# A change to a kernel

A Trainium2 kernel in raw Bass. Each change is traced through the code before it is run; then its result is given, and at the end why.

## The inputs

From the reference program:

~~~python
kernel_name = 'mk_conv_preact_d2_conv_nchw512_r2_ba38c7'
~~~

The reference program's inputs, by name, type and shape:

~~~text
x: float32 [4, 256, 32, 32]
L0_conv_ln_w: float32 [256]
L0_conv_ln_b: float32 [256]
L0_conv_q_w: float32 [256, 256]
L0_conv_k_w: float32 [256, 256]
L0_conv_v_w: float32 [256, 256]
L0_conv_o_w: float32 [256, 256]
L0_conv_W1: float32 [8, 32, 32]
L0_conv_b1: float32 [8, 1, 32]
L0_conv_ttt_ln_w: float32 [8, 32]
L0_conv_ttt_ln_b: float32 [8, 32]
L0_conv_lr_w: float32 [8, 1, 256]
L0_conv_lr_b: float32 [8, 1, 1]
L0_conv_tok_idx_delta: float32 [16]
L0_conv_post_w: float32 [256]
L0_conv_post_b: float32 [256]
L1_conv_W: float32 [256, 281]
L1_conv_bias: float32 [256]
~~~

## The kernel

This version passes the check below. Parts that the changes do not touch are left out, as marked.

~~~python
from contextlib import ExitStack
import numpy as np
import concourse.bass as bass
from concourse import mybir
F32 = mybir.dt.float32
ALU = mybir.AluOpType
ACT = mybir.ActivationFunctionType
AX = mybir.AxisListType
ds = bass.ds
P = 128
B, C, H, W_ = 4, 256, 32, 32
N = H * W_
NT = B * N
J = C // P
NH, HD, CS = 8, 32, 16
NC = N // CS
E = 2
BLK = 512
NBLK = NT // BLK
PER = N // BLK
GROUP = 8
KS = 5
S = KS * KS
PAD = KS // 2
RB = 4
NRB = H // RB
XW = W_ + 2 * PAD
EPS_GN, EPS_LN, EPS_IN, EPS_NORM = 1e-5, 1e-5, 1e-6, 1e-6
CONST = dict(ident=P, mean_c=P, mean_g=P, chunk_ones=P, emask=E, emask_k=E, causal=E * CS, inv_t=CS,
             shift_on=7, shift_off=7, spread=8 * E * HD)
PARAM = dict(ln_w=J, ln_b=J, post_w=J, post_b=J, conv_b=J, g=E, bb=E, g_row=HD, b1_row=HD,
             delta=CS, lr_b=1, w1=J * HD)
def columns(widths):
    at, out = 0, {}
    for name, w in widths.items():
        out[name] = (at, w)
        at += w
    return out, at
CONST_AT, NCONST = columns(CONST)
PARAM_AT, NPARAM = columns(PARAM)
def build(nc, x, out, wq, wk, wv, wo, wlr, wx, ws, params, consts, rope):
    ctx = ExitStack()
    with ctx:
        def sb(name, shape):
            return ctx.enter_context(nc.sbuf_tensor(name, shape, F32))
        def sem(name):
            return ctx.enter_context(nc.semaphore(name))
        X = sb("X", [P, J, NT])
        KP = sb("KP", [P, J, NT])
        QP = sb("QP", [P, J, NT])
        TK = sb("TK", [P, J, 2, NT])
        TT, KN = TK[:, :, 0, :], TK[:, :, 1, :]
        par = sb("par", [P, NPARAM])
        small = sb("small", [P, 512])
        lrh = sb("lrh", [P, NC, B])
        wsm = sb("wsm", [P, J, C])
        work = sb("work", [P, 7712])
        def pcol(name, i=0, n=1, rows=P):
            at = PARAM_AT[name][0] + i
            return par[0:rows, at:at + n]
        used = [0]
        def scol(n):
            used[0] += n
            assert used[0] <= 512
            return small[:, used[0] - n:used[0]]
# ... lines 66 to 69 left out
        amask = scol(E * CS)
        upd_mask = scol(E)
        w0 = scol(J * HD)
        b0 = scol(HD)
        stat = scol(J * B * 2 * 6)
        mv = scol(J * B * 2)
        gm = scol(J * B * 2)
        gdev = scol(J * B)
        tok = scol(CS)
        one = scol(1)
        sqrt_warm = scol(1)
        counts = []
        def value(eng, v):
            if isinstance(v, int):
                return v
            r = eng.alloc_register(f"count{len(counts)}")
            counts.append(r)
            eng.reg_mov(r, v)
            return eng.snap(r, min_val=1, max_val=1 << 12)
        class Carve:
            def __init__(self):
                self.at = 0
            def __call__(self, *dims):
                n = int(np.prod(dims))
                v = work[:, self.at:self.at + n]
                self.at += n
                assert self.at <= work.shape[1], self.at
                if len(dims) == 1:
                    return v
                names = "abcdef"[:len(dims)]
                return v.rearrange(f"p ({' '.join(names)}) -> p {' '.join(names)}",
                                   **dict(zip(names, dims)))
        PS = ctx.enter_context(nc.psum_tensor("PS", [P, 8, BLK], F32))
        cst = sb("cst", [P, NCONST])
        ones_blk = sb("ones_blk", [P, P])
        mask2 = sb("mask2", [P, B * 2 * E * CS])
        pick = sb("pick", [P, 4, P])
        def ccol(name, i=0, n=None, rows=P):
            at, w = CONST_AT[name]
            n = w - i if n is None else n
            return cst[0:rows, at + i:at + i + n]
        ident, mean_c, mean_g = ccol("ident"), ccol("mean_c"), ccol("mean_g")
        def group_norm(block, src, tag, extra_vector=None, extra_loads=None, have_stats=False):
            s_bn, s_mv, s_g1, s_gc, s_dev, s_g2, s_var, s_sd, s_r, s_a = (
                sem(f"{tag}_{n}") for n in ("bn", "mv", "g1", "gc", "dev", "g2", "var", "sd", "r", "a"))
            s_in = [sem(f"{tag}_in{b}") for b in range(B)]
            s_par = sem(f"{tag}_par")
            st = stat.rearrange("p (b h j s) -> p b h j s", b=B, h=PER, s=6)
            @block.sync
            def _(sp):
                if extra_loads:
                    extra_loads(sp, s_in, s_par)
            @block.vector
            def _(dve):
                for b in range(0 if have_stats else B):
                    for j in range(J):
                        if extra_loads:
                            dve.wait_ge(s_in[b], 16)
                        for h in range(PER):
                            nc.vector.bn_stats(
                                st[:, b, h, j, :],
                                src[:, j, b * N + h * BLK:b * N + (h + 1) * BLK]).then_inc(s_bn, 1)
                    if b == 0 and extra_vector:
                        extra_vector(dve, s_par)
                if not have_stats:
                    dve.wait_ge(s_bn, B * J * PER)
                for k in range(B * J):
                    nc.vector.bn_aggr(mv[:, 2 * k:2 * k + 2], st[:, k // J, :, k % J, :]).then_inc(s_mv, 1)
                dve.wait_ge(s_g1, 1)
                nc.vector.tensor_copy(gm, PS[:, 0, 0:2 * B * J]).then_inc(s_gc, 1)
                dve.wait_ge(s_gc, 1)
                dve.wait_ge(s_mv, B * J)
                m2 = mv.rearrange("p (k t) -> p k t", t=2)
                g2 = gm.rearrange("p (k t) -> p k t", t=2)
                nc.vector.tensor_tensor(gdev, m2[:, :, 0], g2[:, :, 0], ALU.subtract).then_inc(s_dev, 1)
                dve.wait_ge(s_dev, 1)
                nc.vector.tensor_tensor(gdev, gdev, gdev, ALU.mult).then_inc(s_dev, 1)
                dve.wait_ge(s_g2, 1)
                nc.vector.tensor_tensor(gdev, PS[:, 1, 0:B * J], g2[:, :, 1], ALU.add).then_inc(s_var, 1)
                dve.wait_ge(s_sd, 1)
                nc.vector.reciprocal(gn_a, gn_a).then_inc(s_r, 1)
                dve.wait_ge(s_r, 1)
                nc.vector.scalar_tensor_tensor(gn_c, g2[:, :, 0], -1.0, gn_a, ALU.mult, ALU.mult
                                               ).then_inc(s_a, 1)
            @block.tensor
            def _(pe):
                if extra_loads:
                    pe.wait_ge(s_par, 32)
                pe.wait_ge(s_mv, B * J)
                nc.tensor.matmul(PS[:, 0, 0:2 * B * J], mean_g, mv, start=True, stop=True).then_inc(s_g1, 1)
                pe.wait_ge(s_dev, 2)
                nc.tensor.matmul(PS[:, 1, 0:B * J], mean_g, gdev, start=True, stop=True).then_inc(s_g2, 1)
            @block.scalar
            def _(act):
                if extra_loads:
                    act.wait_ge(s_k0, 3)
                    nc.scalar.activation(sqrt_warm, eps5, ACT.Sqrt)
                act.wait_ge(s_var, 1)
                nc.scalar.activation(gn_a, gdev, ACT.Sqrt, bias=eps5).then_inc(s_sd, 1)
# ... lines 169 to 171 left out
        sq = carve(J, BLK)
        sd = carve(P)
        kc, ksw = carve(2, BLK), carve(2, BLK)
        wkv = carve(J, 2 * C)
        wl = carve(J, HD)
        sum_x, sum_sq = carve(BLK), carve(BLK)
        wvw = wsm
        lrt = sb("lrt", [P, 8 * B * NH])
        s_k0 = sem("s_k0")
        s_pick = sem("pick_rows")
        s_wl0 = sem("wl_zero")
        s_w, s_rt, s_sp2 = sem("s_w"), sem("ropetab"), sem("spread_table")
        FIRST = CONST_AT["spread"][0]
# ... lines 185 to 198 left out
        with nc.Block() as block:
# ... lines 200 to 202 left out
                def link(ins):
                    n[0] += 1
                    ins.then_inc(s_d, 1)
                    dve.wait_ge(s_d, n[0])
                dve.wait_ge(s_par, 32)
                nc.vector.tensor_scalar(neg_g, pcol("g", 0, E), -1.0, None, ALU.mult).then_inc(s_d, 1)
                nc.vector.tensor_tensor(bbg, pcol("bb", 0, E), pcol("g", 0, E), ALU.mult).then_inc(s_d, 1)
                nc.vector.tensor_tensor(g2row, pcol("g_row", 0, HD), pcol("g_row", 0, HD), ALU.mult
                                        ).then_inc(s_d, 1)
                n[0] = 3
                link(nc.vector.tensor_tensor(tok, ccol("inv_t"), pcol("delta", 0, CS), ALU.add))
                link(nc.vector.tensor_scalar(tok, tok, 0.0, None, ALU.max))
                link(nc.vector.tensor_tensor(
                    amask.rearrange("p (e t) -> p e t", e=E),
                    ccol("causal").rearrange("p (e t) -> p e t", e=E),
                    tok.unsqueeze(1).broadcast_to([P, E, CS]), ALU.mult))
                link(nc.vector.tensor_scalar(amask, amask, -1.0, None, ALU.mult))
                link(nc.vector.tensor_scalar(upd_mask, ccol("emask"), tok[:, CS - 1:CS], -1.0,
                                             ALU.mult, ALU.mult))
                link(nc.vector.tensor_scalar(ones_blk[:, :], ccol("chunk_ones"), tok[:, CS - 1:CS], -1.0,
                                             ALU.mult, ALU.mult))
                w1 = pcol("w1", 0, J * HD).rearrange("p (j d) -> p j d", d=HD)
                link(nc.vector.tensor_reduce(gdev[:, 0:J], w1, AX.X, ALU.add))
                link(nc.vector.tensor_reduce(gdev[:, J:J + 1], pcol("b1_row", 0, HD), AX.X, ALU.add))
                link(nc.vector.scalar_tensor_tensor(
                    w0.rearrange("p (j d) -> p j d", d=HD),
                    gdev[:, 0:J].unsqueeze(2).broadcast_to([P, J, HD]), -1.0 / HD, w1, ALU.mult, ALU.add))
                link(nc.vector.scalar_tensor_tensor(
                    b0, gdev[:, J:J + 1].broadcast_to([P, HD]), -1.0 / HD, pcol("b1_row", 0, HD),
                    ALU.mult, ALU.add))
            @block.gpsimd
            def _(pool):
                pool.memset(eps5, EPS_GN).then_inc(s_k0, 1)
                pool.memset(eps6, EPS_IN).then_inc(s_k0, 1)
                pool.memset(one, 1.0).then_inc(s_k0, 1)
                pool.memset(wl, 0.0).then_inc(s_wl0, 1)
                pool.memset(pick[:, :, :], 0.0).then_inc(s_pick, 1)
                pool.wait_ge(s_pick, 1)
                for g in range(4):
                    pool.memset(pick[HD * g:HD * g + 1, g, :], 1.0).then_inc(s_pick, 1)
            group_norm(block, X, "gn1", derive, first_loads)
        swap = [(i + HD // 2) % HD for i in range(HD)]
        def blk_of(t, i):
            return t[:, ds(i * BLK, BLK)]
        def has(i, n):
            return not isinstance(i, int) or i + n < NBLK
        def layer_norm(tag, src, sq, sd, eps, w, b, scale, spread_bank, ready=None, sums=None, at=None):
            q = {n: sem(f"{tag}_{n}") for n in ("in", "mean", "xc", "sq", "var", "sd", "rs", "wide", "xh", "xn", "add",
                                               "addsq")}
            def tile(i, j):
                return src[:, j, ds((i if at is None else at[i]) * BLK, BLK)]
            def act_a(act, i):
                for j in range(J):
                    scale(act, i, j).then_inc(q["in"], 1)
            def pool_sum(pool, i, first):
                mean, there = value(pool, i + 0), value(pool, i * J + J)
                pool.wait_ge(s_k0, 2)
                pool.wait_ge(q["in"], there)
                if not first:
                    pool.wait_ge(q["mean"], mean)
                nc.gpsimd.tensor_tensor(sums[0], tile(i, 0), tile(i, 1), ALU.add).then_inc(q["add"], 1)
            def pool_sum_squares(pool, i, first):
                var, there = value(pool, i + 0), value(pool, i * J + J)
                pool.wait_ge(s_k0, 2)
                pool.wait_ge(q["sq"], there)
                if not first:
                    pool.wait_ge(q["var"], var)
                nc.gpsimd.tensor_tensor(sums[1], sq[:, 0, :], sq[:, 1, :], ALU.add).then_inc(q["addsq"], 1)
            def pe_mean(pe, i, first):
                if not first:
                    pe.wait_ge(q["xc"], i * J)
                if sums:
                    pe.wait_ge(q["add"], i + 1)
                    nc.tensor.matmul(PS[:, 0, :], mean_c, sums[0], start=True, stop=True
                                     ).then_inc(q["mean"], 1)
                    return
                pe.wait_ge(ready or q["in"], i * J + J)
                for j in range(J):
                    m = nc.tensor.matmul(PS[:, 0, :], mean_c, tile(i, j), start=(j == 0), stop=(j == J - 1))
                m.then_inc(q["mean"], 1)
            def dve_center(dve, i):
                dve.wait_ge(q["mean"], i + 1)
                for j in range(J):
                    nc.vector.tensor_tensor(tile(i, j), tile(i, j), PS[:, 0, :], ALU.subtract
                                            ).then_inc(q["xc"], 1)
            def act_square(act, i, first):
                if not first:
                    act.wait_ge(q["addsq" if sums else "var"], i + 0)
                for j in range(J):
                    act.wait_ge(s_k0, 2)
                    act.wait_ge(q["xc"], i * J + j + 1)
                    nc.scalar.activation(sq[:, j, :], tile(i, j), ACT.Square).then_inc(q["sq"], 1)
            def pe_var(pe, i, first):
                if not first:
                    pe.wait_ge(q["xh"], i * J)
                if sums:
                    pe.wait_ge(q["addsq"], i + 1)
                else:
                    pe.wait_ge(q["sq"], i * J + J)
                parts = (sums[1],) if sums else (sq[:, 0, :], sq[:, 1, :])
                for k, v in enumerate(parts):
                    for g in range(4):
                        m = nc.tensor.matmul(PS[HD * g:HD * g + HD, 1, 0:P], mean_c[:, 0:HD],
                                             v[:, g * P:(g + 1) * P], start=(k == 0),
                                             stop=(k == len(parts) - 1), skip_group_check=True)
                m.then_inc(q["var"], 1)
            def act_sd(act, i, first):
                act.wait_ge(q["var"], i + 1)
                if not first:
                    act.wait_ge(q["wide"], i + 0)
                nc.scalar.activation(sd, PS[:, 1, 0:P], ACT.Sqrt, bias=eps).then_inc(q["sd"], 1)
            def dve_invert(dve, i):
                dve.wait_ge(q["sd"], i + 1)
                nc.vector.reciprocal(sd, sd).then_inc(q["rs"], 1)
            def pe_widen(pe, i, first):
                if first:
                    pe.wait_ge(s_pick, 5)
                pe.wait_ge(q["rs"], i + 1)
                if not first:
                    pe.wait_ge(q["xh"], i * J)
                for g in range(4):
                    m = nc.tensor.matmul(PS[:, spread_bank, g * P:(g + 1) * P], pick[:, g, :], sd,
                                         start=True, stop=True, skip_group_check=True)
                m.then_inc(q["wide"], 1)
            def dve_scale(dve, i):
                dve.wait_ge(q["wide"], i + 1)
                for j in range(J):
                    nc.vector.tensor_tensor(tile(i, j), tile(i, j), PS[:, spread_bank, :], ALU.mult
                                            ).then_inc(q["xh"], 1)
            def act_affine(act, i):
                for j in range(J):
                    act.wait_ge(s_k0, 2)
                    act.wait_ge(q["xh"], i * J + j + 1)
                    nc.scalar.activation(tile(i, j), tile(i, j), ACT.Identity, scale=pcol(w, j),
                                         bias=pcol(b, j)).then_inc(q["xn"], 1)
            return q, tile, act_a, pe_mean, dve_center, act_square, pe_var, act_sd, dve_invert, pe_widen, dve_scale, \
                act_affine, pool_sum, pool_sum_squares
        ga8 = sb("ga8", [P, 2, J, NBLK])
        def spread_gn(dve, s):
            for k, src in enumerate((gn_a, gn_c)):
                for j in range(J):
                    nc.vector.tensor_copy(
                        ga8[:, k, j, :].rearrange("p (b h) -> p b h", h=PER),
                        src.rearrange("p (b j) -> p b j", j=J)[:, :, j].unsqueeze(2).broadcast_to([P, B, PER])
                    ).then_inc(s, 1)
        s_sp, s_qperm = sem("gn_spread"), sem("qperm")
        with nc.Block() as block:
            q1, xt, act_a, pe_mean, dve_center, act_square, pe_var, act_sd, dve_invert, pe_widen, dve_scale, \
                act_affine, pool_sum, pool_sum_squares = \
                layer_norm("ln1", X, sq, sd, eps5, "ln_w", "ln_b",
                           lambda act, i, j: nc.scalar.activation(
                               X[:, j, ds(i * BLK, BLK)], X[:, j, ds(i * BLK, BLK)], ACT.Identity,
                               scale=ga8[:, 0, j, ds(i, 1)], bias=ga8[:, 1, j, ds(i, 1)]),
                           1, sums=(sum_x, sum_sq))
            s_proj, s_kc, s_ksw, s_ksin, s_rope, s_tt, s_lr, s_kperm, s_ttf, s_tr, s_sig, s_spread, s_lrh = (
                sem(n) for n in ("proj", "kc", "ksw", "ksin", "rope", "tt", "lr", "kperm", "ttf", "lr_tr", "sig",
                                 "lr_spread", "lr_h"))
            NPJ = 7
            def rate_rows(i):
                if isinstance(i, int) and i == 0:
                    return lrt[:, 0:P]
                return X[:, 0, ds((i - 1) * BLK, P)]
            @block.sync
            def _(sp):
                def permute(i, first):
                    if not first:
                        sp.wait_ge(s_kperm, i * 128)
                    sp.wait_ge(s_rope, i * 2 * J + J)
                    for k in range(J):
                        for a2 in range(2):
                            for e in range(E):
                                a = 2 * k + a2
                                r = 2 * HD * a2 + HD * e
                                sp.dma_start(KN[HD * a:HD * a + HD, e, ds(i * BLK, BLK)],
                                             KP[r:r + HD, k, ds(i * BLK, BLK)]).then_inc(s_kperm, 16)
# ... lines 378 to 381 left out
                sp.wait_ge(s_sp2, 16)
            @block.tensor
            def _(pe):
                pe.wait_ge(s_w, 64)
                def proj(i, m, first):
                    if m < 2 * J:
                        lhs = lambda j: wkv[:, j, m * P:(m + 1) * P]
                    else:
                        lhs = lambda j: wvw[:, j, (m - 2 * J) * P:(m - 2 * J + 1) * P]
                    if not first:
                        if m < 2 * J:
                            pe.wait_ge(s_ksw, (i - 1) * (2 * J) + m + 1)
                        else:
                            pe.wait_ge(s_tt, (i - 1) * J + m - 2 * J + 1)
                        if m == 0:
                            pe.wait_ge(s_lr, i + 0)
                    for j in range(J):
                        mm = nc.tensor.matmul(PS[:, 2 + m, :], lhs(j), xt(i, j), start=(j == 0), stop=(j == J - 1))
                    mm.then_inc(s_proj, 1)
                def rates(i):
                    pe.wait_ge(s_ksw, value(pe, i * (2 * J) + 1))
                    for j in range(J):
                        for g in range(4):
                            mm = nc.tensor.matmul(PS[HD * g:HD * g + HD, 2, 0:P], wl[:, j, :],
                                                  xt(i, j)[:, g * P:(g + 1) * P], start=(j == 0),
                                                  stop=(j == J - 1), skip_group_check=True)
                    mm.then_inc(s_proj, 1)
                def body(i, first):
# ... lines 410 to 428 left out
                pe.wait_ge(s_lr, NBLK)
                pe.wait_ge(q1["xh"], NBLK * J)
                for i in range(NBLK):
                    tr = nc.tensor.transpose(PS[:, 1 + i // 4, (i % 4) * P:(i % 4 + 1) * P], rate_rows(i), ident)
                tr.then_inc(s_tr, 1)
                pe.wait_ge(s_sig, 2)
                pe.wait_ge(s_sp2, 16)
                pe.wait_ge(q1["xc"], NBLK * J)
                for n in range(8):
                    for e in range(E):
                        for a in range(4):
                            mm = nc.tensor.matmul(
                                PS[HD * a:HD * a + HD, 0, n * 8 * B:(n + 1) * 8 * B],
                                ccol("spread", (n * E + e) * HD, HD),
# ... lines 443 to 447 left out
                def rope_in(i, m, first):
                    t = m % 2
                    dve.wait_ge(s_proj, i * NPJ + m + 1)
                    if not (first and m < 2):
                        dve.wait_ge(s_rope, i * (2 * J) + m - 1)
                    h = ds((i % PER) * BLK, BLK)
                    nc.vector.tensor_tensor(kc[:, t, :], PS[:, 2 + m, :], cosT[:, h], ALU.mult).then_inc(s_kc, 1)
                    nc.vector.stream_shuffle(ksw[:, t, :], PS[:, 2 + m, :], swap).then_inc(s_ksw, 1)
                def finish_target(i):
                    dve.wait_ge(s_kperm, i * 128 + 128)
                    for j in range(J):
                        dve.wait_ge(s_tt, i * J + j + 1)
                        nc.vector.scalar_tensor_tensor(TT[:, j, ds(i * BLK, BLK)], KN[:, j, ds(i * BLK, BLK)],
                                                       pcol("g", j), TT[:, j, ds(i * BLK, BLK)],
                                                       ALU.mult, ALU.add).then_inc(s_ttf, 1)
                def body(i, first):
                    if has(i, 2):
                        dve_center(dve, i + 2)
                    if has(i, 1):
                        dve_invert(dve, i + 1)
                    for m in range(2 * J):
                        rope_in(i, m, first)
                        if m == J - 1 and has(i, 1):
                            dve_scale(dve, i + 1)
                    if not first:
                        finish_target(i - 1)
# ... lines 474 to 494 left out
            def _(pool):
                def rope_out(i, m):
                    t = m % 2
                    dst = (KP if m < J else QP)[:, m % J, ds(i * BLK, BLK)]
                    h = ds((i % PER) * BLK, BLK)
                    done = value(pool, i * (2 * J) + (m + 1))
                    pool.wait_ge(s_rt, 32)
                    pool.wait_ge(s_ksw, done)
                    nc.gpsimd.tensor_tensor(ksw[:, t, :], ksw[:, t, :], sinT[:, h], ALU.mult).then_inc(s_ksin, 1)
                    pool.wait_ge(s_rt, 32)
                    pool.wait_ge(s_ksin, done)
                    nc.gpsimd.tensor_tensor(dst, ksw[:, t, :], kc[:, t, :], ALU.add).then_inc(s_rope, 1)
                def body(i):
                    if has(i, 3):
                        pool_sum(pool, i + 3, False)
                    if has(i, 2):
                        pool_sum_squares(pool, i + 2, False)
                    for m in range(2 * J):
                        rope_out(i, m)
# ... lines 514 to 525 left out
                def v_out(i, j):
                    act.wait_ge(s_proj, i * NPJ + 2 * J + j + 2)
                    nc.scalar.activation(TT[:, j, ds(i * BLK, BLK)], PS[:, 2 + 2 * J + j, :], ACT.Identity,
                                         scale=neg_g[:, j:j + 1], bias=bbg[:, j:j + 1]).then_inc(s_tt, 1)
                def lr_out(i):
                    act.wait_ge(s_proj, i * NPJ + 2 * J + 1)
                    nc.scalar.activation(rate_rows(i), PS[:, 2, 0:P], ACT.Identity, bias=pcol("lr_b")
                                         ).then_inc(s_lr, 1)
                def body(i):
                    if has(i, 1):
                        act_sd(act, i + 1, False)
                    if has(i, 3):
                        act_a(act, i + 3)
                    if has(i, 2):
                        act_square(act, i + 2, False)
                    if has(i, 1):
                        act_affine(act, i + 1)
                    lr_out(i)
                    for j in range(J):
                        v_out(i, j)
# ... lines 546 to 567 left out
        R = [carve(J, B, HD + 2 * CS) for _ in range(2)]
        TKH = [carve(2, B, HD) for _ in range(2)]
        KHX = [carve(B, E, HD) for _ in range(2)]
        S1 = [carve(B * 2, CS) for _ in range(2)]
        AM = [carve(B, 2, E, CS) for _ in range(2)]
        Bs = [carve(B, HD) for _ in range(2)]
        Z1, ZC, PZ, TS, SQ, YL, YC, WX = (carve(B, HD) for _ in range(8))
        YY = carve(2, B, HD)
        GL = [carve(B, HD) for _ in range(2)]
        ZQ = [carve(B, HD) for _ in range(2)]
        SQQ, ZN, ZT = (carve(B, HD) for _ in range(3))
# ... lines 579 to 582 left out
        sums, cc = carve(2 * B), carve(2, B)
        def bc(v, n=HD):
            return v.unsqueeze(2).broadcast_to([P, v.shape[1], n])
        WB, BB, ZB, QB = 0, 2, (3, 4), (5, 6)
        ZW = HD + 2 * CS
        sq, sd = carve(J, BLK), carve(P)
        spare = KP[:, :, :].rearrange("p j n -> p (j n)")[:, 3 * J * (H + 2 * PAD) * W_:]
        wxt = spare[:, 0:J * C].rearrange("p (j c) -> p j c", j=J)
# ... lines 591 to 593 left out
        ORDER = [i * PER + h for h in range(PER) for i in range(B)]
        s_xr = [sem(f"xr{b}") for b in range(B)]
        def gain(act, i, j):
            return nc.scalar.activation(blk_of(TT[:, j, :], ORDER[i]), blk_of(TT[:, j, :], ORDER[i]), ACT.Identity,
                                        scale=pcol("g", j), bias=pcol("bb", j))
        q2, ot, act_a, pe_mean, dve_center, act_square, pe_var, act_sd, dve_invert, pe_widen, \
            dve_scale, act_affine, _, _ = \
            layer_norm("ln2", TT, sq, sd, eps6, "post_w", "post_b", gain,
                       4, ready=s_pre, at=ORDER)
        with nc.Block() as block:
            names = ("init wcopy bcopy kt2 qt2 qr kr tkh khx base qbase corr s1 am z p sq ss sz zc v sd r ts y yp m u u2 "
                     "yl c w yc gl upd attn zq sqq ssq sdq rq zn zt ot").split()
            q = {n: sem(f"scan_{n}") for n in names}
            def chunk(t, c):
                return t.rearrange("p j (b n) -> p (j b) n", b=B)[:, :, ds(c * CS, CS)]
            def past(c, n):
                return c >= n if isinstance(c, int) else n <= 4
            def run_chunks(eng, body):
                for c in range(4):
                    body(c, c % 2)
                with eng.Fori(2, NC // 2 - 2) as pair:
                    c = pair * 2
                    body(c, 0)
                    body(c + 1, 1)
                for c in range(NC - 4, NC):
                    body(c, c % 2)
            GAIN_AT, PRE_AT = NC // 2 + 8, NC - 8
            is_last = lambda c: isinstance(c, int) and c == NC - 1
            near_end = lambda c: isinstance(c, int) and c >= NC - 2
            @block.tensor
            def _(pe):
                for k in range(J):
                    nc.tensor.matmul(PS[:, WB + k, 0:B * HD].rearrange("p (b d) -> p b d", b=B), ident,
                                     w0[:, k * HD:(k + 1) * HD].unsqueeze(1).broadcast_to([P, B, HD]),
                                     start=True, stop=True, skip_group_check=True)
                nc.tensor.matmul(PS[:, BB, 0:B * HD].rearrange("p (b d) -> p b d", b=B), ident,
                                 b0.unsqueeze(1).broadcast_to([P, B, HD]), start=True, stop=True,
                                 skip_group_check=True).then_inc(q["init"], 1)
                def base(n, p, ready, state):
                    pe.wait_ge(q["init"], 1)
                    pe.wait_ge(q["kt2"], ready)
                    pe.wait_ge(q["qr"], ready)
                    pe.wait_ge(q["kr"], min(n + 1, NC - 1) if isinstance(n, int) else ready)
                    pe.wait_ge(q["wcopy"], state)
                    for b in range(B):
                        for k in range(J):
                            for a2 in range(2):
                                r, a = 2 * HD * a2, 2 * k + a2
                                mm = nc.tensor.matmul(
                                    PS[HD * a:HD * a + HD, ZB[p], b * ZW:b * ZW + ZW],
                                    KT2[p][r:r + 64, k * B + b, :, :].rearrange("p e t -> p (e t)"),
                                    R[p][r:r + 64, k, b, :], start=(b == 0), stop=False,
                                    skip_group_check=True)
                    mm.then_inc(q["base"], 1)
                def grads(width, bank, p, part):
                    for b in range(B):
                        for a in range(4):
                            mm = nc.tensor.matmul(PS[HD * a:HD * a + HD, bank, b * width:b * width + HD],
                                                  AM[p][HD * a:HD * a + HD, b, part, :, :].rearrange(
                                                      "p e t -> p (e t)"),
                                                  GL[p][HD * a:HD * a + HD, b, :],
                                                  start=False, stop=True, skip_group_check=True)
                    return mm
                def update(p):
                    for b in range(B):
                        for a in range(4):
                            k, a2 = divmod(a, 2)
                            nc.tensor.matmul(PS[2 * HD * a2:2 * HD * a2 + 2 * HD, WB + k, b * HD:b * HD + HD],
                                             KHX[p][HD * a:HD * a + HD, b, :, :].rearrange("p e d -> p (e d)"),
                                             GL[p][HD * a:HD * a + HD, b, :],
                                             start=False, stop=True, skip_group_check=True)
                    for a in range(4):
                        rows = slice(HD * a, HD * a + HD)
                        mm = nc.tensor.matmul(PS[rows, BB, 0:B * HD], ones_blk[rows, rows],
                                              GL[p][rows, :, :].rearrange("p b d -> p (b d)"),
                                              start=False, stop=True, skip_group_check=True)
                    mm.then_inc(q["upd"], 1)
                def body(c, p):
                    o = 1 - p
                    done, now, nxt = value(pe, c), value(pe, c + 1), value(pe, c + 2)
                    before = value(pe, c - 1) if past(c, 2) else None
                    if past(c, 1):
                        pe.wait_ge(q["init"], 1)
# ... lines 677 to 684 left out
                        grads(HD, QB[o], o, 0).then_inc(q["attn"], 1)
                    else:
                        base(0, 0, 1, 1)
                    if not is_last(c):
# ... lines 689 to 694 left out
                    for b in range(B):
                        for k in range(J):
                            for a2 in range(2):
                                r, a = 2 * HD * a2, 2 * k + a2
                                mm = nc.tensor.matmul(
                                    PS[HD * a:HD * a + HD, QB[p], b * HD:b * HD + HD],
                                    QT2[p][r:r + 64, k * B + b, :, :].rearrange("p e t -> p (e t)"),
                                    R[o][r:r + 64, k, b, 0:HD], start=(b == 0), stop=False,
                                    skip_group_check=True)
                    mm.then_inc(q["qbase"], 1)
                run_chunks(pe, body)
# ... lines 706 to 709 left out
                def project(i, first):
# ... lines 711 to 715 left out
                    for m in range(J):
# ... lines 717 to 720 left out
                        for j in range(J):
                            mm = nc.tensor.matmul(PS[:, 2 + m, :], wsm[:, j, m * P:(m + 1) * P], ot(i, j),
                                                  start=(j == 0), stop=(j == J - 1))
                        mm.then_inc(s_o, 1)
# ... lines 725 to 732 left out
            def _(dve):
                def rows_of(c, p):
                    if past(c, 2):
                        dve.wait_ge(q["khx"], c - 1)
                    nc.vector.transpose(
                        TKH[p].rearrange("p s b d -> p (s b d)"),
                        TK[:, :, :, :].rearrange("p e s (b n) -> p (s b) e n", b=B)[:, :, :, ds(c * CS, CS)]
                    ).then_inc(q["tkh"], 1)
                def out_rows(c, p):
                    dve.wait_ge(q["attn"], c + 1)
                    if past(c, 2):
                        dve.wait_ge(q["zn"], c - 1)
                    nc.vector.tensor_tensor(ZQ[p], PS[:, QB[p], 0:B * HD].rearrange("p (b d) -> p b d", b=B),
                                            Bs[p], ALU.add).then_inc(q["zq"], 1)
                def out_var(c):
                    dve.wait_ge(q["sqq"], c + 1)
                    nc.vector.tensor_reduce(ssq, SQQ, AX.X, ALU.add).then_inc(q["ssq"], 1)
                def out_r(c):
                    dve.wait_ge(q["sdq"], c + 1)
                    o = 1 - c % 2
                    nc.vector.reciprocal(sdq[o], sdq[o]).then_inc(q["rq"], 1)
                def out_turn(c):
                    dve.wait_ge(q["zn"], c + 1)
                    nc.vector.transpose(ZT.rearrange("p b d -> p (b d)"), ZN.rearrange("p b d -> p (b d)")
                                        ).then_inc(q["zt"], 1)
                def body(c, p):
                    zb = PS[:, ZB[p], 0:B * ZW].rearrange("p (b n) -> p b n", b=B)[:, :, 0:HD]
                    if past(c, 1):
                        dve.wait_ge(q["corr"], c + 0)
                    else:
                        dve.wait_ge(q["s1"], 1)
                    dve.wait_ge(q["bcopy"], max(c, 1) if isinstance(c, int) else c + 0)
                    nc.vector.tensor_tensor(Z1, zb, Bs[1 - p] if past(c, 1) else Bs[0], ALU.add
                                            ).then_inc(q["z"], 1)
                    dve.wait_ge(q["z"], c + 1)
# ... lines 768 to 777 left out
                    if past(c, 4):
                        out_turn(c - 4)
                    dve.wait_ge(q["sd"], c + 1)
                    dve.wait_ge(q["tkh"], c + 1)
                    nc.vector.tensor_tensor(TS, TKH[p][:, 0, :, :], bc(sd1), ALU.mult).then_inc(q["ts"], 1)
                    dve.wait_ge(q["v"], c + 1)
                    if past(c, 3):
                        dve.wait_ge(q["sdq"], c - 2)
                        nc.vector.reciprocal(vq[p], vq[p]).then_inc(q["r"], 1)
                    else:
                        nc.vector.reciprocal(var1[p], var1[p]).then_inc(q["r"], 1)
                    dve.wait_ge(q["ts"], c + 1)
# ... lines 790 to 834 left out
                def statistics(i):
                    for m in range(J):
                        dve.wait_ge(s_x1, i * J + m + 1)
                        nc.vector.bn_stats(
                            stat.rearrange("p (k s) -> p k s", s=6)[:, ORDER[i] * J + m, :],
                            blk_of(KN[:, m, :], ORDER[i])).then_inc(s_st2, 1)
# ... lines 841 to 854 left out
                def blocks(c, p):
                    if past(c, 2):
                        pool.wait_ge(q["base"], c - 1)
                    nc.gpsimd.tensor_tensor(
                        KT2[p], chunk(KP, c).unsqueeze(2).broadcast_to([P, J * B, E, CS]),
                        ccol("emask_k").unsqueeze(1).unsqueeze(3).broadcast_to([P, J * B, E, CS]),
                        ALU.mult).then_inc(q["kt2"], 1)
                def queries(c, p):
                    if past(c, 2):
                        pool.wait_ge(q["base"], c - 1)
                    nc.gpsimd.tensor_copy(R[p].rearrange("p k b n -> p (k b) n")[:, :, HD:HD + CS],
                                          chunk(QP, c)).then_inc(q["qr"], 1)
                def masks(c, p):
                    pool.wait_ge(q["s1"], c + 1)
                    if past(c, 2):
                        pool.wait_ge(q["attn"], c - 1)
                    nc.gpsimd.tensor_tensor(
                        AM[p].rearrange("p b s e t -> p (b s) e t"),
                        S1[p].unsqueeze(2).broadcast_to([P, 2 * B, E, CS]),
                        mask2.rearrange("p (k e t) -> p k e t", e=E, t=CS), ALU.mult).then_inc(q["am"], 1)
                def out_norm(c, p):
                    if past(c, 1):
                        pool.wait_ge(q["zt"], c + 0)
                    nc.gpsimd.tensor_tensor(ZN, ZQ[p], bc(sdq[1 - p]), ALU.mult).then_inc(q["zn"], 1)
# ... lines 879 to 902 left out
                def pre(i):
                    for j in range(J):
                        pool.wait_ge(q2["in"], i * J + j + 1)
                        pool.wait_ge(s_qperm, 16 * 2 * J * E)
                        nc.gpsimd.tensor_tensor(blk_of(TT[:, j, :], ORDER[i]), blk_of(TT[:, j, :], ORDER[i]),
                                                blk_of(X[:, j, :], ORDER[i]), ALU.add).then_inc(s_pre, 1)
                def residual(i):
                    pool.wait_ge(s_xr[ORDER[i] // PER], 16)
                    for m in range(J):
                        pool.wait_ge(s_oc, i * J + m + 1)
                        nc.gpsimd.tensor_tensor(blk_of(KN[:, m, :], ORDER[i]), blk_of(X[:, m, :], ORDER[i]),
                                                blk_of(KN[:, m, :], ORDER[i]), ALU.add).then_inc(s_x1, 1)
# ... lines 915 to 929 left out
            def _(act):
                wb = PS[:, WB:WB + J, 0:B * HD].rearrange("p k (b d) -> p k b d", b=B)
                def state_w(p):
                    for k in range(J):
                        w = nc.scalar.activation(R[p][:, k, :, 0:HD], wb[:, k, :, :], ACT.Copy)
                    return w
                def state_b(p):
                    nc.scalar.activation(Bs[p], PS[:, BB, 0:B * HD].rearrange("p (b d) -> p b d", b=B),
                                         ACT.Copy).then_inc(q["bcopy"], 1)
                def khx(c, p):
                    act.wait_ge(q["tkh"], c + 1)
                    for e in range(E):
                        kx = nc.scalar.activation(KHX[p][:, :, e, :], TKH[p][:, 1, :, :], ACT.Copy,
                                                  scale=upd_mask[:, e:e + 1])
                    kx.then_inc(q["khx"], 1)
                def next_k(c, p):
                    if past(c, 2):
                        act.wait_ge(q["base"], c - 1)
                    nc.scalar.activation(R[p].rearrange("p k b n -> p (k b) n")[:, :, HD + CS:ZW],
                                         chunk(KP, c + 1), ACT.Copy).then_inc(q["kr"], 1)
                def qt2(c, p):
                    if past(c, 2):
                        act.wait_ge(q["qbase"], c - 1)
                    for e in range(E):
                        a = nc.scalar.activation(QT2[p][:, :, e, :], chunk(QP, c), ACT.Copy,
                                                 scale=ccol("emask_k", e, 1))
                    a.then_inc(q["qt2"], 1)
                def products(c, p):
                    act.wait_ge(q["base"], c + 1)
                    nc.scalar.activation(
                        S1[p].rearrange("p (b s) t -> p b (s t)", b=B),
                        PS[:, ZB[p], 0:B * ZW].rearrange("p (b n) -> p b n", b=B)[:, :, HD:ZW],
                        ACT.Identity, bias=one).then_inc(q["s1"], 1)
                def out_square(c, p):
                    act.wait_ge(q["zq"], c + 1)
                    nc.scalar.activation(SQQ, ZQ[p], ACT.Square).then_inc(q["sqq"], 1)
                def out_sd(c, p):
                    act.wait_ge(q["ssq"], c + 1)
                    if past(c, 2):
                        act.wait_ge(q["zn"], c - 1)
                    nc.scalar.activation(sdq[1 - p], ssq, ACT.Sqrt, bias=eps6, scale=1.0 / HD).then_inc(q["sdq"], 1)
                def out_store(c):
                    act.wait_ge(q["zt"], c + 1)
                    nc.scalar.activation(
                        TT.rearrange("p e (b n) -> p e b n", b=B)[:, :, :, ds(c * CS, CS)],
                        ZT.rearrange("p b (e t) -> p e b t", e=E), ACT.Copy).then_inc(q["ot"], 1)
                def body(c, p):
                    act.wait_ge(q["z"], c + 1)
                    nc.scalar.activation(SQ, Z1, ACT.Square).then_inc(q["sq"], 1)
                    act.wait_ge(q["ss"], c + 1)
                    nc.scalar.activation(sd1, ss, ACT.Sqrt, bias=eps6, scale=1.0 / HD).then_inc(q["sd"], 1)
                    if past(c, 1):
                        act.wait_ge(q["u2"], c + 0)
# ... lines 983 to 1013 left out
                def output(i):
                    for m in range(J):
                        act.wait_ge(s_o, i * J + m + 1)
                        nc.scalar.activation(blk_of(X[:, m, :], ORDER[i]), PS[:, 2 + m, :], ACT.Copy
                                             ).then_inc(s_oc, 1)
                def follow(i):
                    if i > 0:
                        output(i - 1)
                    if has(i, 1):
                        act_sd(act, i + 1, False)
                    if has(i, 2):
                        act_square(act, i + 2, False)
                    if has(i, 4):
                        act_a(act, i + 4)
                    if has(i, 1):
                        act_affine(act, i + 1)
# ... lines 1030 to 1063 left out
        NXP = J * XW * W_
        XP = [flat(KP)[:, s * NXP:(s + 1) * NXP].rearrange("p (j r x) -> p j r x", j=J, x=W_)
              for s in range(3)]
        NG = NRB * KS * XW
        GW = KS * W_
        G = flat(QP)[:, 0:NG]
        STAGES = [(NRB * KS, XW, 16, 20), (NRB * KS, 20, 8, 12), (NRB * KS, 12, 4, 8),
                  (NRB * KS, 8, 2, 6), (NRB * KS, 6, 1, KS)]
        FIRST_BIT = 2
        carve = Carve()
        DST, SRC = [], [G.rearrange("p (r w) -> p r w", w=XW)]
        at = [flat(QP), NG]
# ... lines 1076 to 1083 left out
        TMP = [flat(X)[:, k * 2048:k * 2048 + r * kept].rearrange("p (r w) -> p r w", w=kept)
               for k, (r, w, _, kept) in zip((0, 1, 2, 0, 1), STAGES)]
        YB = [TT[:, 1, s * 2048:(s + 1) * 2048].rearrange("p (k n) -> p k n", k=PER * J)
              for s in range(2)]
        DN = carve(NRB, S)
        DSQ = carve(NRB, S)
        nrm = carve(NRB)
        DT = carve(N)
        ov = out.rearrange("b (j p) n -> p j b n", p=P)
        with nc.Block() as block:
# ... lines 1094 to 1099 left out
            NS = len(STAGES)
            CV = PER * J
            CB = (2, 3, 6, 7)
            @block.sync
            def _(sp):
                def store(b, p, h):
                    if b == B - 1 and h == PER - 1:
                        sp.wait_ge(s_ylast, 1)
                        sp.wait_ge(s_y, b * CV + (h + 1) * J - 1)
                    else:
                        sp.wait_ge(s_y, b * CV + (h + 1) * J)
                    for o in range(J):
                        sp.dma_start(ov[:, o, ds(b, 1), h * BLK:(h + 1) * BLK].rearrange("p b n -> p (b n)"),
                                     YB[p][:, h * J + o, :]).then_inc(s_out[p], 16)
# ... lines 1114 to 1119 left out
            def _(pool):
# ... lines 1121 to 1126 left out
                def fin(b, p, k):
                    h, o = divmod(k, J)
                    pool.wait_ge(s_relu, b * CV + k + 1)
                    nc.gpsimd.tensor_tensor(YB[p][:, k, :], YB[p][:, k, :],
                                            KN[:, o, ds(b * N + h * BLK, BLK)], ALU.add).then_inc(s_y, 1)
                for b in range(B):
                    for k in range(CV - (b == B - 1)):
                        fin(b, b % 2, k)
            @block.tensor
            def _(pe):
                pe.wait_ge(s_w2, 32)
                pe.wait_ge(s_pad, 1)
                def gram(b):
                    pe.wait_ge(s_xg, b * J + J)
                    for g in range(NRB // 2):
                        if b or g >= 2:
                            pe.wait_ge(s_gs, b * (NRB // 2) + g - 1)
                        for rb in (2 * g, 2 * g + 1):
                            for j in range(J):
                                for r in range(RB):
                                    row = RB * rb + r
                                    mm = nc.tensor.matmul(
                                        PS[W_ * r:W_ * r + W_, g % 2, (rb % 2) * GW:(rb % 2 + 1) * GW],
                                        XP[b % 3][:, j, PAD + row, :],
# ... lines 1151 to 1153 left out
                def conv(b, k):
                    h, o = divmod(k, J)
                    if b:
                        pe.wait_ge(s_relu, (b - 1) * CV + k + 1)
                    for j in range(J):
                        nc.tensor.matmul(PS[:, CB[k], :], wxt[:, j, o * P:(o + 1) * P],
                                         XP[b % 3][:, j, PAD + 16 * h:PAD + 16 * h + 16, :].rearrange(
                                             "p r x -> p (r x)"), start=(j == 0), stop=False)
                def turn(b):
                    pe.wait_ge(s_dn, b + 1)
                    if b:
                        pe.wait_ge(s_dtc, b * 2)
                    for rb in range(NRB):
                        tr = nc.tensor.transpose(PS[0:S, 4 + rb // 4, (rb % 4) * P:(rb % 4 + 1) * P],
                                                 DN[:, rb, :], ident)
                        if rb % 4 == 3:
                            tr.then_inc(s_dt, 1)
                def described(b, k):
                    h, o = divmod(k, J)
                    pe.wait_ge(s_dtc, b * 2 + h + 1)
                    nc.tensor.matmul(PS[:, CB[k], :], wsw[0:S, o * P:(o + 1) * P],
                                     DT[0:S, h * BLK:(h + 1) * BLK], start=False, stop=True
                                     ).then_inc(s_conv, 1)
# ... lines 1177 to 1190 left out
            def _(dve):
                def body(b, first):
# ... lines 1193 to 1203 left out
                    D = DST[-1].rearrange("p (a r) w -> p a (r w)", r=KS)
# ... lines 1205 to 1223 left out
                def scale(b):
                    if b >= 3:
                        act.wait_ge(s_conv, (b - 2) * CV)
                    for j in range(J):
                        nc.scalar.activation(
                            XP[b % 3][:, j, PAD:PAD + H, :].rearrange("p r x -> p (r x)"),
                            KN[:, j, b * N:(b + 1) * N], ACT.Identity, scale=gn_a[:, b * J + j:b * J + j + 1],
                            bias=gn_c[:, b * J + j:b * J + j + 1]).then_inc(s_xg, 1)
                def evacuate(b):
                    if b:
                        act.wait_ge(s_st, (b - 1) * NS + 1)
                    for g in range(NRB // 2):
                        act.wait_ge(s_gram, b * (NRB // 2) + g + 1)
                        nc.scalar.activation(
                            G.rearrange("p (a r x) -> p a r x", a=NRB, x=XW)[:, 2 * g:2 * g + 2, :, PAD:PAD + W_]
                            .rearrange("p a r x -> p (a r) x"),
                            PS[:, g % 2, 0:2 * GW].rearrange("p (r x) -> p r x", x=W_), ACT.Copy
                        ).then_inc(s_gs, 1)
                def norm(b):
                    act.wait_ge(s_dss, b + 1)
                    nc.scalar.activation(nrm, nrm, ACT.Sqrt, bias=eps6).then_inc(s_dsd, 1)
                def descriptor(b):
                    if b:
                        act.wait_ge(s_conv, b * CV)
                    for h in range(2):
                        act.wait_ge(s_dt, b * 2 + h + 1)
                        nc.scalar.activation(DT[0:S, h * BLK:(h + 1) * BLK], PS[0:S, 4 + h, :], ACT.Copy
                                             ).then_inc(s_dtc, 1)
                def relu(b):
                    p = b % 2
                    if b >= 2:
                        act.wait_ge(s_out[p], (b // 2) * 16 * CV)
                    for k in range(CV):
                        h, o = divmod(k, J)
                        act.wait_ge(s_conv, b * CV + k + 1)
                        nc.scalar.activation(YB[p][:, k, :], PS[:, CB[k], :], ACT.Relu,
                                             bias=pcol("conv_b", o)).then_inc(s_relu, 1)
# ... lines 1261 to 1272 left out
def constants():
# ... lines 1274 to 1294 left out
    rope = np.stack([np.tile(np.concatenate([cos, cos]), (P // HD, 1)),
                     np.tile(np.concatenate([-sin, sin]), (P // HD, 1))], 1)
    return np.ascontiguousarray(table), np.ascontiguousarray(rope.astype(np.float32))
def kernel(x, L0_conv_ln_w, L0_conv_ln_b, L0_conv_q_w, L0_conv_k_w, L0_conv_v_w, L0_conv_o_w, L0_conv_W1,
# ... lines 1299 to 1304 left out
    rows = [4 * e + g for g in range(4) for e in range(E)]
    def stationary(w):
        return np.ascontiguousarray(a(w).T.reshape(J, P, -1).transpose(1, 0, 2))
    def by_head(w):
        return a(w).reshape(NH, HD, C)[paired].reshape(C, C)
    def channels(v):
        return a(v).reshape(J, P).T
    pars = dict(
# ... lines 1313 to 1317 left out
        delta=np.tile(a(L0_conv_tok_idx_delta)[None], (P, 1)),
        lr_b=np.tile(a(L0_conv_lr_b).reshape(NH, 1), (P // NH, 1)),
# ... lines 1320 to 1332 left out
    aps = {k: nc.dram_tensor(f"in_{k}", arrays[k].shape, F32, kind="ExternalInput").ap() for k in order}
    o = nc.dram_tensor("out_0", (B, C, N), F32, kind="ExternalOutput").ap()
# ... lines 1335 to 1339 left out
~~~

## The check

Each version is built for the chip and then run in the instruction-level simulator with its race detector on. The run must end, and the outputs must be finite and agree with the reference within bounds. A version can fail by a data race, a semaphore race, a deadlock, NaN or inf, wrong values, a read of memory that it has not written, or a refusal by the build. The simulator fills memory that was never written with NaN and refuses most reads of bytes that still belong to an earlier tile. The race detector takes semaphore waits and drains, with what follows from them, as order. Queue order serves between TensorE's matmuls and transposes, except in the row-tile case below; on another engine it does not order a compute instruction's write after an earlier compute instruction's read, whatever the distance. It also counts as data races, when nothing orders them, two engines on one PSUM bank and 32-partition quadrant, reads included; two matmuls from different row tiles of one tiling mode into one bank and quadrant; and two Pool instructions in which different Q7 cores both read or both write the same 16 partitions, the cores being counted from each operand's start partition. A wait on an engine's compute instruction covers its earlier compute instructions. Most reads of SBUF or PSUM bytes last written under another tensor's name are refused, padding included.

## Change 1, to the kernel above

~~~diff
--- before.py
+++ after.py
@@ -321,14 +321,24 @@
                 if not first:
                     pe.wait_ge(q["xh"], i * J)
                 for g in range(4):
-                    m = nc.tensor.matmul(PS[:, spread_bank, g * P:(g + 1) * P], pick[:, g, :], sd,
-                                         start=True, stop=True, skip_group_check=True)
+                    if spread_bank == 1:
+                        m = nc.tensor.matmul(PS[:, 1, g * P:(g + 1) * P], pick[:, g, :], sd,
+                                             start=True, stop=True, skip_group_check=True)
+                    else:
+                        rows = slice(HD * g, HD * g + HD)
+                        m = nc.tensor.matmul(PS[:, spread_bank + g, 0:P], pick[rows, g, :], sd[rows, :],
+                                             start=True, stop=True, skip_group_check=True)
                 m.then_inc(q["wide"], 1)
             def dve_scale(dve, i):
                 dve.wait_ge(q["wide"], i + 1)
                 for j in range(J):
-                    nc.vector.tensor_tensor(tile(i, j), tile(i, j), PS[:, spread_bank, :], ALU.mult
-                                            ).then_inc(q["xh"], 1)
+                    if spread_bank == 1:
+                        nc.vector.tensor_tensor(tile(i, j), tile(i, j), PS[:, 1, :], ALU.mult
+                                                ).then_inc(q["xh"], 1)
+                    else:
+                        quarters = tile(i, j).rearrange("p (g n) -> p g n", g=4)
+                        nc.vector.tensor_tensor(quarters, quarters, PS[:, spread_bank:spread_bank + 4, 0:P],
+                                                ALU.mult).then_inc(q["xh"], 1)
             def act_affine(act, i):
                 for j in range(J):
                     act.wait_ge(s_k0, 2)
~~~

### Trace

1. Hunks in order.
 - `pe_widen`: for `spread_bank == 1` (ln1) the matmul keeps bank 1, K = 128. Otherwise (ln2, `spread_bank` = 4) matmul g takes `pick[rows, g, :]` and `sd[rows, :]` with rows 32g to 32g+31, and writes `PS[:, 4 + g, 0:P]`, so banks 4, 5, 6, 7.
 - `dve_scale`: ln1 still reads `PS[:, 1, :]`. ln2 views the tile as [P, 4, 128] and multiplies by `PS[:, 4:8, 0:P]`. Semaphores `wide` and `xh` keep their counts.

2. ln1 path. `layer_norm("ln1", ..., 1, sums=...)` passes the bank as 1, so both branches reduce to the old text with `PS[:, 1, ...]`. Nothing moves there.

3. Does the K = 32 slice still hold the one that selects the row? The writers are `pool.memset(pick[:, :, :], 0.0)` and then `pool.memset(pick[HD * g:HD * g + 1, g, :], 1.0)`. In slice g the only nonzero row is 32g: 0, 32, 64, 96.
 - g = 0: rows 0 to 31 include row 0. g = 2: rows 64 to 95 include 64. g = 3: rows 96 to 127 include 96.
 - The 96 dropped rows of each slice were zeros. The output is therefore `sd[32g, n]` on all 128 partitions, as before.
 - `pe.wait_ge(s_pick, 5)` on the first call covers the five increments.

4. Is `sd` whole and correctly placed? `pe_var` writes `PS[HD * g:HD * g + HD, 1, 0:P]` from `v[:, g * P:(g + 1) * P]`, so rows 32g onward hold the variances of columns 128g to 128g+127. `act_sd` fills `sd` [128, 128] and `reciprocal(sd, sd)` increments `rs`. `pe.wait_ge(q["rs"], i + 1)` precedes the matmuls, so every row is written.

5. Column mapping. `quarters` index (g, n) is tile column 128g + n, and it meets `PS[:, 4 + g, n]` = reciprocal for column 128g + n. For g = 3, n = 127: column 511 meets bank 7, column 127, written by matmul 3. Columns 128 to 511 of each bank are not read. The values agree with the old single bank.

6. Legality. Could the operands be refused?
 - Stationary `pick[96:128, 3, :]` is [32, 128] and moving `sd[96:128, :]` is [32, 128]; both start at partition 96, a row tile start. The Trainium skill's tensor engine page allows K = 32 slices at 32i, with the row position taken from the operands' start. `update` already builds K = 32 matmuls at 96, though with 32 output columns; here M is 128 from output partition 0, which is column tile 0 at full width, the page's plain row tiling.
 - Output is 128 fp32 columns, within one bank.
 - The vector operand spans four banks with step 512 in a later dimension, 2 KiB per partition; it stays inside `PS` [P, 8, 512], since `spread_bank + 4` = 8. There is one PSUM input. The advanced-details page says one instruction may read several banks.
 - `ot(i, j)` uses `at[i]`, a list index, hence a Python integer; splitting 512 contiguous columns as 4 × 128 is regular.

7. Do different row tiles meet in one bank? Within one call: tile 0 goes to bank 4, tile 1 to 5, tile 2 to 6, tile 3 to 7. On the next call each tile returns to its own bank. No pair of row tiles shares a bank and quadrant inside ln2. Each `start=True` clears bits only in its own bank, and every group has a single matmul.

8. One increment for four row tiles: `m.then_inc(q["wide"], 1)` sits on tile 3. The tensor engine page gives matmuls as starting and completing in program order, with a single increment on the last tile sound. The check also lets a wait on a compute instruction cover that engine's earlier compute instructions. So `dve.wait_ge(q["wide"], i + 1)` covers banks 4 to 7, and `act.wait_ge(q["wide"], i + 0)` before the next `sd` write covers all four reads of `sd`.

9. Reuse of the banks by successive blocks. With i = 0, nothing in ln2 has used them. With i = 1, `pe.wait_ge(q["xh"], 2)` follows both reads of block 0. With i = 7, the wait is for 14, both reads of block 6. The vector engine's j = 0 and j = 1 reads are thus finished before the four writes.

10. Other users of 4 to 7 during the output phase. `pe_mean` uses bank 0, `pe_var` and `act_sd` bank 1, `project` writes `PS[:, 2 + m, :]` with m = 0, 1, so banks 2 and 3, and `output` reads those. None meets 4 to 7 in the printed lines.

11. Hand-over from the scan is the delicate place, because `ZB, QB = (3, 4), (5, 6)`. Bank 4 was already taken over; banks 5 and 6 are newly written, 7 is idle in the scan.
 - The final chunk is 63, p = 1: `grads(HD, QB[o], o, 0)` for it goes to bank 6, read by `out_rows(63, 1)`; chunk 62 uses bank 5.
 - Could `pe_widen` for block 0 start while the vector engine reads bank 6? It waits for `rs` ≥ 1, which comes from `dve_invert(0)`. If `out_rows(63)` precedes that on the vector queue, the wait covers it; `out_rows` itself waits for `attn` ≥ 64, so the grads into bank 6 from row tiles 0 to 3 are ordered too.
 - The vector tail (790 to 834, 841 to 854) and the PE tail (706 to 709, 725 to 732) are left out, so the exact position is unseen. `pe_mean` reuses bank 0, which is the scan's `WB`, so LN2 work on PE has to follow the state's use, near or after the scan's end. No printed line puts `dve_invert(0)` ahead of `out_rows(63)`.

12. After this block the convolution uses `CB = (2, 3, 6, 7)` and banks 4, 5 for `turn`. They are in a later `nc.Block()`. In addition LN2's last vector reads precede the `statistics` that feed the next norm: affine follows `xh`, projection follows affine, `s_x1` follows the projection. The reads are finished by then.

13. Weighing. Values, shapes, row positions and increments agree. The riskiest access is the first write of banks 5 and 6 after the scan; `pe.wait_ge(q["rs"], i + 1)` closes it through the vector queue, provided the unseen tail drains `out_rows` first. The second risk is a refusal over the mixed row tiling, for which no printed rule stands. The forecast is a pass.

Verdict before the run: it passes the check (chance of passing: 77 in 100).

### Result

The version passed the check.

## Why change 1 passed

A near version failed with a data race:

~~~text
PsumBankConflict: PSUM bank conflict (core 0): PE WRITE(PS) and the earlier PE WRITE(PS) both use PSUM bank 1, partitions 0-31, and nothing orders them: the earlier instruction is PE instruction #9 and engine PE is only synchronized with PE instructions through #8. PSUM collision: two Tensor Engine matmuls from different row tiles (stationary operands at SBUF partitions 0 and 32, tiling mode 32x128) write the same PSUM bank quadrant (partitions 0-127 and 0-127) without ordering. The PE array runs different row tiles of one tiling mode concurrently; on trn2 this is NRT error 1004 (PSUM_COLLISION) at 4 or more fp32 columns per matmul and silently wrong sums at 1-2 columns.
[cut]
~~~

From that version to this one:

~~~diff
--- before.py
+++ after.py
@@ -104,5 +104,5 @@
         ones_blk = sb("ones_blk", [P, P])
         mask2 = sb("mask2", [P, B * 2 * E * CS])
-        pick = sb("pick", [P, P])
+        pick = sb("pick", [P, 4, P])
         def ccol(name, i=0, n=None, rows=P):
             at, w = CONST_AT[name]
@@ -237,8 +237,8 @@
                 pool.memset(one, 1.0).then_inc(s_k0, 1)
                 pool.memset(wl, 0.0).then_inc(s_wl0, 1)
-                pool.memset(pick[:, :], 0.0).then_inc(s_pick, 1)
+                pool.memset(pick[:, :, :], 0.0).then_inc(s_pick, 1)
                 pool.wait_ge(s_pick, 1)
                 for g in range(4):
-                    pool.memset(pick[HD * g:HD * g + 1, :], 1.0).then_inc(s_pick, 1)
+                    pool.memset(pick[HD * g:HD * g + 1, g, :], 1.0).then_inc(s_pick, 1)
             group_norm(block, X, "gn1", derive, first_loads)
         swap = [(i + HD // 2) % HD for i in range(HD)]
@@ -322,13 +322,22 @@
                     pe.wait_ge(q["xh"], i * J)
                 for g in range(4):
-                    rows = slice(HD * g, HD * g + HD)
-                    m = nc.tensor.matmul(PS[:, spread_bank, g * P:(g + 1) * P], pick[rows, :], sd[rows, :],
-                                         start=True, stop=True, skip_group_check=True)
+                    if spread_bank == 1:
+                        m = nc.tensor.matmul(PS[:, 1, g * P:(g + 1) * P], pick[:, g, :], sd,
+                                             start=True, stop=True, skip_group_check=True)
+                    else:
+                        rows = slice(HD * g, HD * g + HD)
+                        m = nc.tensor.matmul(PS[:, spread_bank + g, 0:P], pick[rows, g, :], sd[rows, :],
+                                             start=True, stop=True, skip_group_check=True)
                 m.then_inc(q["wide"], 1)
             def dve_scale(dve, i):
                 dve.wait_ge(q["wide"], i + 1)
                 for j in range(J):
-                    nc.vector.tensor_tensor(tile(i, j), tile(i, j), PS[:, spread_bank, :], ALU.mult
-                                            ).then_inc(q["xh"], 1)
+                    if spread_bank == 1:
+                        nc.vector.tensor_tensor(tile(i, j), tile(i, j), PS[:, 1, :], ALU.mult
+                                                ).then_inc(q["xh"], 1)
+                    else:
+                        quarters = tile(i, j).rearrange("p (g n) -> p g n", g=4)
+                        nc.vector.tensor_tensor(quarters, quarters, PS[:, spread_bank:spread_bank + 4, 0:P],
+                                                ALU.mult).then_inc(q["xh"], 1)
             def act_affine(act, i):
                 for j in range(J):
~~~

The place that could most easily have broken is `pe_widen`, where the four ln2 matmuls are four 32-row tiles with a full 128-partition output. A skill page and the message give the rule: matmuls from different row tiles of one tiling mode must not write one bank and quadrant without ordering. Queue order does not serve there.

The line `PS[:, spread_bank + g, 0:P]` gives row tile g bank 4 + g, so banks 4, 5, 6 and 7 have one writer each. For ln1 the stationary is `pick[:, g, :]` with all of `sd`, K = 128, so its four writes into bank 1 are not from different row tiles. The third dimension of `pick` makes this possible: slice g holds its only ones in row 32g.

The near version used `pick[rows, :]`, `sd[rows, :]` for both norms and wrote `PS[:, spread_bank, g * P:(g + 1) * P]`. Its message names bank 1, stationary partitions 0 and 32 and mode 32x128, which are g = 0 and g = 1 of ln1. Disjoint columns did not help. In ln2 the same lines would have put all four tiles in bank 4; that collision is not shown by the cut message. `dve_scale` reads the four banks back in matching quarters.

On a chip. No chip run of this version is shown, and a pass in the simulator leaves that open.

The trace in hindsight. The forecast was right. Step 7 decided it, with step 2 for ln1, although step 2 does not say that K = 128 is what keeps bank 1 safe.

Step 6 is false in "though with 32 output columns": the first loop of `update` uses E × HD = 64 columns; only the `ones_blk` loop has 32. Step 11 is right that chunk 63 uses bank 6 and chunk 62 bank 5, but the printed `grads(HD, QB[o], o, 0)` in the body of chunk 63 has o = 0 and serves chunk 62 in bank 5; chunk 63's own final grads are in left-out lines.

Step 11 rested on the unseen tails. The pass settles, for the simulator, the hand-over of banks 5 and 6 and the doubt about refusal.

To carry over. When a full-height matmul is cut into 32-row tiles, check that different row tiles never write one PSUM bank and quadrant unordered: disjoint columns are no protection, so give each row tile its own bank or its own quadrant, order the writes with a wait or an explicit drain, or keep K = 128.
